# A change to a kernel

A Trainium2 kernel in raw Bass. Each change is traced through the code before it is run; then its result is given, and at the end why.

## The inputs

From the reference program:

~~~python
kernel_name = 'mk_seq_postln_d2_jaxref_r8_17a64d'
~~~

The reference program's inputs, by name, type and shape:

~~~text
L0_attn_x: float32 [8, 512, 128]
L0_attn_Wk: float32 [128, 128]
L0_attn_Wq: float32 [128, 128]
L0_attn_Wv: float32 [128, 128]
L0_attn_Wo: float32 [128, 128]
L0_attn_bo: float32 [128]
L0_attn_kln_g: float32 [8]
L0_attn_kln_b: float32 [8]
L0_attn_qln_g: float32 [8]
L0_attn_qln_b: float32 [8]
L0_ffn_gamma_x: float32 [128]
L0_ffn_gamma_slot: float32 [128]
L0_ffn_slot_embeds: float32 [8, 64, 128]
L0_ffn_w1: float32 [128, 512]
L0_ffn_w2: float32 [512, 128]
L1_attn_Wq: float32 [128, 128]
L1_attn_Wk: float32 [128, 128]
L1_attn_Wv: float32 [128, 128]
L1_attn_Wb: float32 [128, 16]
L1_attn_Wo: float32 [128, 128]
L1_attn_ln1: float32 [128]
L1_attn_ln2: float32 [128]
L1_attn_Wg: float32 [128, 512]
L1_attn_Wu: float32 [128, 512]
L1_attn_Wd: float32 [512, 128]
L1_ffn_w1_w: float32 [512, 128]
L1_ffn_w1_s: float32 [512]
L1_ffn_w2_w: float32 [512, 128]
L1_ffn_w2_s: float32 [512]
L1_ffn_h1_w: float32 [512, 512]
L1_ffn_h1_s: float32 [512]
L1_ffn_h2_w: float32 [512, 512]
L1_ffn_h2_s: float32 [512]
L1_ffn_w3_w: float32 [128, 512]
L1_ffn_w3_s: float32 [128]
~~~

## The kernel

This version passes the check below. Parts that the changes do not touch are left out, as marked.

~~~python
from contextlib import ExitStack
import numpy as np
import concourse.bass as bass
from concourse import mybir
F32 = mybir.dt.float32
F32R = mybir.dt.float32r
BF16 = mybir.dt.bfloat16
I32 = mybir.dt.int32
ALU = mybir.AluOpType
ACT = mybir.ActivationFunctionType
X = mybir.AxisListType.X
P = 128
B, S, D = 8, 512, 128
NT = S // P
NH, HD = 16, 8
NG = NH // 4
NE, NS = 8, 64
N = NE * NS
HID = 512
HC = HID // P
QW = 3 * D + NH
CH = 4
TS = 64
# ... lines 24 to 29 stand in the diff
RSQRT_SEED = 1597463007.0
RSQRT_SCALE = 64.0 / 9
CREDIT = 1
class Handoff:
    def __init__(self, ready, taken, banks, uses):
        self.ready, self.taken, self.banks = ready, taken, banks
        self.order = [u for u, _ in uses]
        self.engine = dict(uses)
        self.total = {e: sum(x == e for _, x in uses) for e in taken}
# ... lines 39 to 58 left out
class Ring:
# ... lines 60 to 65 left out
    def wait_free(self, pe, use, now, before):
# ... lines 67 to 72 left out
class Order:
    def __init__(self, eng, done, per, i, first):
        self.eng, self.sem, self.base, self.n, self.first, self.per = eng, done, i * per, 0, first, per
        self.between = None
    def mark(self, ins):
        ins.then_inc(self.sem, 1)
        self.n += 1
# ... lines 80 to 85 left out
    def step(self, ins):
        self.mark(ins)
        self.complete()
    def end(self, name):
        assert self.n == self.per, (name, self.n, self.per)
def build(nc, A, out, taps=None):
    ctx = ExitStack()
    with ctx:
        def sb(name, shape, dt=F32):
            return ctx.enter_context(nc.sbuf_tensor(name, shape, dt))
        def sem(name):
            return ctx.enter_context(nc.semaphore(name))
        ps = ctx.enter_context(nc.psum_tensor("ps", [P, 8, 512], F32))
# ... lines 99 to 129 left out
        f_s = sb("f_s", [P, 4, HC])
# ... lines 131 to 139 left out
            def take(self, *shape):
                n = int(np.prod(shape))
                ap = arena[:, self.at:self.at + n]
                self.at += n
                assert self.at <= ARENA, self.at
                if len(shape) == 2:
                    return ap.rearrange("p (a b) -> p a b", a=shape[0])
                if len(shape) == 3:
                    return ap.rearrange("p (a b c) -> p a b c", a=shape[0], b=shape[1])
                if len(shape) == 4:
                    return ap.rearrange("p (a b c d) -> p a b c d", a=shape[0], b=shape[1], c=shape[2])
                return ap
# ... lines 152 to 209 left out
        c2 = Carve()
        mix = c2.take(2, 3 * HD, TS)
        beta = c2.take(2, TS)
        x2t = [c2.take(4, D) for _ in range(2)]
# ... lines 214 to 218 left out
        k_d = c2.take(2, HD, TS)
        k_c = c2.take(TS, HD)
        q_c = c2.take(2, TS, HD)
        wu = [c2.take(TS, 2 * HD) for _ in range(2)]
        gram = c2.take(NC, 6)
        pairs_m = c2.take(NC, 6, HD)
        fold_m = pairs_m.rearrange("p c n d -> p (c n d)")
# ... lines 226 to 235 stand in the diff
        o_c = c2.take(HD, TS)
        o_T = c2.take(S)
        hn = c2.take(4, D)
        hn_T = c2.take(S)
        h1 = c2.take(4, D)
        y3 = c2.take(4, D)
        y4 = c2.take(4, D)
# ... lines 243 to 246 left out
        x3 = [c2.take(4, D) for _ in range(2)]
        x3_T = c2.take(S)
        x4 = c2.take(4, D)
        gate = c2.take(2, S)
        up = c2.take(2, S)
# ... lines 252 to 263 left out
        pool_done, act_done, dve_done = sem("pool_done"), sem("act_done"), sem("dve_done")
        x_loaded = sem("x_loaded")
        x_biased = sem("x_biased")
        f_ready, f_act, f_dve = sem("f_ready"), sem("f_act"), sem("f_dve")
        g_ready, g_act, tail_done = sem("g_ready"), sem("g_act"), sem("tail_done")
        pv_ready, pv_act = sem("pv_ready"), sem("pv_act")
        t_ready, t_act, t_dve = sem("t_ready"), sem("t_act"), sem("t_dve")
        n_ready, n_act, n_dve = sem("n_ready"), sem("n_act"), sem("n_dve")
        moe_done, rec_done = sem("moe_done"), sem("rec_done")
        qk_squared, qk_normed = sem("qk_squared"), sem("qk_normed")
        split_done, split_stored, rep_loaded, max_placed = (
            sem("split_done"), sem("split_stored"), sem("rep_loaded"), sem("max_placed"))
        s_ready, s_taken = sem("s_ready"), sem("s_taken")
        p_arrived, p_causal = sem("p_arrived"), sem("p_causal")
        p_ready, p_taken = sem("p_ready"), sem("p_taken")
        x1_ready, xr_ready, top_ready, inv_ready = sem("x1_ready"), sem("xr_ready"), sem("top_ready"), sem("inv_ready")
        x2_ready, proj_stored = sem("x2_ready"), sem("proj_stored")
        beta_ready = sem("beta_ready")
        v_placed, front_done = sem("v_placed"), sem("front_done")
        att_ready = sem("att_ready")
        x2_loaded = [sem("x2_loaded_even"), sem("x2_loaded_odd")]
# ... lines 285 to 290 stand in the diff
        gated1, gated2 = sem("gated1"), sem("gated2")
        qk_made, qkd_done, om_made, om_summed = sem("qk_made"), sem("qkd_done"), sem("om_made"), sem("om_summed")
        ln3_done, ln4_done, hn_done = sem("ln3_done"), sem("ln4_done"), sem("hn_done")
        l_loaded = [sem("l_loaded_even"), sem("l_loaded_odd")]
        l_squared, l_kb = sem("l_squared"), sem("l_kb")
        scan_done = sem("scan_done")
# ... lines 297 to 303 stand in the diff
        V = Handoff(pv_ready, {"act": pv_act}, [6], [(f"pvT{g}", "act") for g in range(NG)])
        N1 = Handoff(n_ready, {"act": n_act, "dve": n_dve}, [],
                     [(f"pv{g}", "dve") for g in range(NG)] + [("aT", "act"), ("ao", "dve"), ("x1T", "act")])
        T = Handoff(t_ready, {"act": t_act, "dve": t_dve}, [],
                    [(f"L{t}", "act") for t in range(NT)] + [(f"M{t}", "act") for t in range(4)]
                    + [(f"cT{t}", "act") for t in range(NT)] + [(f"dT{t}", "dve") for t in range(4)]
                    + [("sn", "act"), ("slots", "act")] + [(f"h{c}", "act") for c in range(HC)]
                    + [("pr", "act"), ("mo", "dve")])
        G = Handoff(g_ready, {"act": g_act}, [], [("x2T", "act")] + [(f"c{t}", "act") for t in range(NT)])
# ... lines 313 to 315 left out
                                (T, "dT2"), (T, "dT3"), (T, "sn"), (N1, "pv1"), (T, "slots"), (T, "h0"), (T, "h1"),
                                (T, "h2"), (N1, "pv2"), (T, "h3"), (T, "pr"), (N1, "pv3"), (T, "mo"), (N1, "aT"), (G, "x2T"),
                                (N1, "ao"), (G, "c0"), (G, "c1"), (G, "c2"), (G, "c3"), (N1, "x1T"), (F, "nmT")])
        A1 = Handoff(a1_ready, {"act": a1_act, "dve": a1_dve}, [],
                     [("wo", "dve"), ("hT", "act")] + [(f"{n}{c}", "act") for c in range(HC) for n in "gu"]
                     + [("fT", "act"), ("fo", "dve"), ("x3T", "act")])
# ... lines 322 to 332 stand in the diff
            per = {0: 4, 1: 2}.get(it, 1)
            for g0 in range(0, NG, per):
                for pr in range(2):
                    x_units.append((it, pr, list(range(g0, g0 + per))))
        NX = len(x_units)
        p_units = [(g, jt, pr) for g in range(NG) for jt in range(NT) for pr in range(2)]
# ... lines 339 to 354 left out
        def _(sp):
# ... lines 356 to 392 left out
            def load_x(b, first=False):
                if not first:
                    sp.wait_ge(x_biased, CREDIT + b)
                    sp.wait_ge(f_ready, CREDIT + F.filled("xT", b - 1))
                sp.dma_start(xb, A["L0_attn_x"][bass.ds(b, 1), :, :].rearrange("o (t p) d -> p (o t) d", p=P)) \
                    .then_inc(x_loaded, 16)
            def replicate(b):
                sp.wait_ge(split_done, CREDIT + b + 1)
                for rep, j, parts in ((q_rep, 0, (0, 0, 1)), (k_rep, 1, (0, 1, 0))):
                    for c, part in enumerate(parts):
                        sp.dma_start(rep[:, c, :, :], hilo[:, j, part, :].bitcast(F32)).then_inc(split_stored, 16)
                sp.wait_ge(split_stored, CREDIT + (b + 1) * 96)
                sp.wait_ge(p_ready, CREDIT + b * len(p_units))
                for rep, dst in ((q_rep, qr), (k_rep, kr)):
                    sp.dma_start(dst[:, :, :].bitcast(F32), rep.rearrange("(g h) c d t -> (h c d) g t", g=NG)) \
                        .then_inc(rep_loaded, 16)
            def place_maxima(b):
                sp.wait_ge(f_dve, CREDIT + F.emptied("nmT", b))
                for g in range(NG):
                    sp.dma_start(qr[24:P:32, g, :].bitcast(F32), nm_T[4 * g:4 * g + 4, :]) \
                        .then_inc(max_placed, 16)
            def store(b):
                sp.wait_ge(beta_ready, CREDIT + b + 1)
                sp.dma_start(proj_d[:, bass.ds(b, 1), :, :].rearrange("j o p t -> p (j o) t"), proj) \
                    .then_inc(proj_stored, 16)
                sp.dma_start(beta_d[bass.ds(b, 1), :, :].rearrange("o h t -> (o h) t"), beta_s) \
                    .then_inc(proj_stored, 16)
# ... lines 420 to 470 left out
            def step(load, mlp, done, h, further=False):
                if load is not None:
                    load_mix(load, h)
                if mlp is not None:
                    turn_o(mlp, not further)
                if done is not None:
                    store_x4(done)
                if mlp is not None:
                    sp.wait_ge(a1_dve, CREDIT + A1.emptied("fo", mlp))
                    if load is not None:
                        load_x2(load - 1, 1 - h)
# ... lines 482 to 502 left out
            sp.wait_ge(stored, CREDIT + N2 * 32)
        @block.gpsimd
        def _(g):
# ... lines 506 to 520 left out
            def squares(b):
                g.wait_ge(f_act, CREDIT + F.emptied(f"qkv{NT - 1}", b))
                g.wait_ge(qk_normed, CREDIT + b)
                g.tensor_tensor(qk_sq, qk, qk, ALU.mult).then_inc(qk_squared, 1)
            def low_parts(b):
                g.wait_ge(f_act, CREDIT + F.emptied("kT", b))
                g.tensor_tensor(hilo[:, :, 1, :], qk_T, hilo[:, :, 0, :].bitcast(F32), ALU.subtract) \
                    .then_inc(split_done, 1)
            def place_v(b):
                g.wait_ge(pv_ready, CREDIT + b * len(V.order))
                g.tensor_tensor(v_aug[:, :, :, 0:HD], v_new.rearrange("p t (h d) -> p t h d", d=HD),
                                v_aug[:, :, :, HD:HD + 1].broadcast_to([P, NT, NH, HD]), ALU.mult).then_inc(v_placed, 1)
            def add_bias(b):
                g.wait_ge(x_loaded, CREDIT + (b + 1) * 16)
                g.wait_ge(x1_ready, CREDIT + b)
                g.tensor_tensor(xbo, xb, bias_o[:, :].unsqueeze(1).broadcast_to([P, NT, D]), ALU.add) \
                    .then_inc(x_biased, 1)
            def causal(b, gg, jt):
                g.wait_ge(p_taken, CREDIT + b * len(p_units) + gg * PU + 2 * jt + 2)
                g.sem_inc(p_arrived, 1)
                block = prob[:, gg % 2, :, p_off[jt]:p_off[jt] + P]
                g.affine_select(out=block, in_=block, compare_op=ALU.is_ge, fill=0.0, base=0,
                                pattern=[[0, 4], [1, P]], channel_multiplier=-1).then_inc(p_causal, 1)
# ... lines 544 to 563 left out
            g.wait_ge(proj_stored, CREDIT + B * 48)
            def squares2(t, h):
                g.wait_ge(l_loaded[h], CREDIT + (t - h) * 32 + 64)
                g.wait_ge(norms_done, CREDIT + t * DVE_NORMS)
                g.tensor_tensor(l_sq, mix[:, h, 0:2 * HD, :], mix[:, h, 0:2 * HD, :], ALU.mult).then_inc(l_squared, 1)
            def normalise(t, h):
                g.wait_ge(norms_done, CREDIT + (t + 1) * DVE_NORMS)
# ... lines 571 to 573 left out
                g.tensor_tensor(k_c, by_time(1), along(r_k), ALU.mult).then_inc(l_kb, 1)
                g.tensor_tensor(wu[h][:, :, 0:HD], by_time(1), along(r_beta), ALU.mult).then_inc(l_kb, 1)
                g.tensor_tensor(wu[h][:, :, HD:2 * HD], by_time(2), along(beta[:, h, :]), ALU.mult).then_inc(l_kb, 1)
                g.tensor_tensor(k_d[:, h, :, :], mix[:, h, HD:2 * HD, :], r_k.unsqueeze(1).broadcast_to([P, HD, TS]),
                                ALU.mult).then_inc(l_kb, 1)
                g.tensor_tensor(q_c[:, h, :, :], by_time(0), along(r_q), ALU.mult).then_inc(l_kb, 1)
            def score_products(t, h):
                g.wait_ge(l_kb, CREDIT + (t + 1) * 5)
                g.wait_ge(qkd_done, CREDIT + t)
                qc = q_c[:, h, :, :].rearrange("p (c j) d -> p c j d", j=CH)
                kc = k_c.rearrange("p (c j) d -> p c j d", j=CH)
                for r, at in PAIRS:
                    last = g.tensor_tensor(qk_m[:, :, at:at + r + 1, :], kc[:, :, 0:r + 1, :],
                                           qc[:, :, r, :].unsqueeze(2).broadcast_to([P, NC, r + 1, HD]), ALU.mult)
                last.then_inc(qk_made, 1)
# ... lines 589 to 595 stand in the diff
                _, at = PAIRS[r]
                g.tensor_tensor(o_m[half][r][:, :, :, 0:HD], state[h][:, cs, :, :],
                                qc[:, cs, r, :].unsqueeze(2).broadcast_to([P, HALF, HD, HD]), ALU.mult)
                g.tensor_tensor(o_m[half][r][:, :, :, HD:HD + r + 1], u_c[h][:, cs, :, 0:r + 1],
                                qkd[:, h, cs, at:at + r + 1].unsqueeze(2).broadcast_to([P, HALF, HD, r + 1]), ALU.mult) \
                    .then_inc(om_made, 1)
            def gate_ab(t, c):
                if c == 0:
                    g.wait_ge(a2_ready, CREDIT + t * len(A2.order))
                g.wait_ge(a2_act, CREDIT + A2.emptied(f"b{c}", t))
                g.tensor_tensor(hid_a[:, c, :], up[:, c % 2, :], gate[:, c % 2, :], ALU.mult).then_inc(gated2, 1)
            def gate_gu(t, c):
                if c == 0:
                    g.wait_ge(a1_ready, CREDIT + t * len(A1.order))
                g.wait_ge(a1_act, CREDIT + A1.emptied(f"u{c}", t))
                g.tensor_tensor(hid_g[:, c, :], up[:, c % 2, :], gate[:, c % 2, :], ALU.mult).then_inc(gated1, 1)
            def normalise_h(t, h):
                g.wait_ge(h_done, CREDIT + (t + 1) * DVE_H)
                g.tensor_tensor(hn, h1, st_h[:, 5, :].unsqueeze(2).broadcast_to([P, 4, D]), ALU.mult).then_inc(hn_done, 1)
                g.tensor_tensor(x2t[h], x2t[h], h1, ALU.add).then_inc(x2_added, 1)
            def step(scan, after, mlp, last, h):
                for c in range(2):
                    if last is not None:
                        gate_ab(last, c)
                for c in range(4):
                    if mlp is not None:
                        out_products(mlp, 1 - h, 1, c)
                    if last is not None and c < 2:
                        gate_ab(last, c + 2)
                if scan is not None:
                    score_products(scan, h)
                if after is not None:
                    squares2(after, 1 - h)
                    normalise(after, 1 - h)
                if mlp is not None:
                    normalise_h(mlp, 1 - h)
                    for c in range(HC):
                        gate_gu(mlp, c)
                if scan is not None:
                    for r in range(CH):
                        out_products(scan, h, 0, r)
# ... lines 637 to 648 left out
        def _(pe):
# ... lines 650 to 668 left out
            def transpose_x(b, turn):
                pe.wait_ge(x_loaded, CREDIT + (b + 1) * 16)
                transposes("xT", turn, [xb[:, t, :] for t in range(NT)]).then_inc(f_ready, 1)
            def project_qkv(b, turn, t):
                pe.wait_ge(f_act, CREDIT + F.emptied("xT", b))
                pe.matmul(fill(f"qkv{t}", turn)[:, 0:3 * D], xT[:, t * P:(t + 1) * P], w_qkv[:, :],
                          start=True, stop=True).then_inc(f_ready, 1)
            def transpose_qk(b, turn):
                pe.wait_ge(qk_normed, CREDIT + b + 1)
                transposes("qT", turn, [qk_n[:, t, 0:D] for t in range(NT)]).then_inc(f_ready, 1)
                transposes("kT", turn, [qk_n[:, t, D:2 * D] for t in range(NT)]).then_inc(f_ready, 1)
# ... lines 680 to 701 left out
            def scores(b, gg, jt):
                for k in range(gg * PU + 2 * jt, gg * PU + 2 * jt + 2):
                    _, _, pr = p_units[k]
# ... lines 705 to 791 left out
            def slot(b, moe, front, tail, before):
                now = {h: i for h, i in ((N1, b), (T, moe), (F, front), (G, tail)) if i is not None}
# ... lines 794 to 891 left out
            now = slot(0, None, 1, None, first[0])
            now = slot(1, 0, 2, None, now)
            now = slot(2, 1, 3, 0, now)
            with pe.Fori(0, B - 4) as i:
                slot(i + 3, i + 2, i + 4, i + 1, {N1: i + 2, T: i + 1, F: i + 3, G: i})
            now = slot(B - 1, B - 2, None, B - 3, {N1: B - 2, T: B - 3, F: B - 1, G: B - 4})
            now = slot(None, B - 1, None, B - 2, now)
# ... lines 899 to 966 left out
            def step(mlp, last, h, before):
                now = {hand: t for hand, t in ((A1, mlp), (A2, last)) if t is not None}
                turn = (now, before)
                if last is not None:
                    gates_ab(last, turn)
                    for k in range(HC):
                        layer_m(last, turn, k)
                    layer_n(last, turn, 0)
                    layer_n(last, turn, 1)
                if mlp is not None:
                    project_o(mlp, turn)
                if last is not None:
                    layer_n(last, turn, 2)
                if mlp is not None:
                    turn_h(mlp, turn)
                    gates_gu(mlp, turn)
                    mlp_out(mlp, turn)
                if last is not None:
                    layer_n(last, turn, 3)
                if mlp is not None:
                    turn_f(mlp, turn)
                if last is not None:
                    last_out(last, turn)
                    turn_y(last, turn)
                if mlp is not None:
                    turn_x3(mlp, turn, 1 - h)
                return now
            now = step(0, None, 1, {})
            now = step(1, 0, 0, now)
            now = step(2, 1, 1, now)
# ... lines 997 to 999 left out
            now = step(7, 6, 0, {A1: 6, A2: 5})
            step(None, 7, 1, now)
        @block.scalar
        def _(act):
# ... lines 1004 to 1013 left out
            def take(R, use, b, dst, src, func=ACT.Copy, **kw):
                act.wait_ge(R.ready, CREDIT + R.filled(use, b))
                bank = ring.bank(use) if use in ring.place else R.bank(use)
                return act.activation(dst, src(ps[:, bank, :]), func, **kw)
# ... lines 1018 to 1062 left out
            def take_gathered(b):
                act.wait_ge(inv_ready, CREDIT + b + 1)
                for c in range(4):
                    r = take(T, "sn", b, slots_n[:, c, :], lambda p: p[:, c * P:(c + 1) * P], ACT.Identity,
                             scale=z_inv[:, 1, c:c + 1])
# ... lines 1068 to 1073 left out
            def take_expert_out(b):
                take(T, "pr", b, done_e, lambda p: p.rearrange("p (c s) -> p c s", c=4)).then_inc(t_act, 1)
            def take_att(b):
                take(N1, "aT", b, act_T, lambda p: p).then_inc(n_act, 1)
            def take_x2(b):
                take(G, "x2T", b, x2T, lambda p: p).then_inc(g_act, 1)
            def take_projections(b):
                act.wait_ge(proj_stored, CREDIT + b * 48)
                for j in range(3):
                    take(G, f"c{j}", b, proj[:, j, :], lambda p: p, ACT.Silu).then_inc(g_act, 1)
                take(G, "c3", b, beta_s, lambda p: p[0:NH, :], ACT.Tanh, scale=0.5).then_inc(g_act, 1)
            def take_x1(b):
                take(N1, "x1T", b, x1T, lambda p: p).then_inc(n_act, 1)
# ... lines 1087 to 1151 left out
            def take2(H, use, t, dst, src=lambda p: p, func=ACT.Copy, **kw):
                act.wait_ge(H.ready, CREDIT + H.filled(use, t))
                return act.activation(dst, src(ps[:, ring2.bank(use), :]), func, **kw)
            def take_gu(t, last):
                for c in range(HC):
                    if c >= 2:
                        act.wait_ge(gated1, CREDIT + t * HC + c - 1)
                    elif last is not None:
# ... lines 1160 to 1173 stand in the diff
                take2(A2, f"n{c}", t, hid_n[:, c, :], func=ACT.Gelu, scale=f_s[:, 3, c:c + 1]).then_inc(a2_act, 1)
            def square_h(t):
                act.wait_ge(h_added, CREDIT + t + 1)
                for j in range(4):
                    r = act.activation(hn[:, j, :], h1[:, j, :], ACT.Square, accum_out=st_h[:, 1, j:j + 1])
                r.then_inc(h_squared, 1)
            def apply_norm(dst, y, s):
                for j in range(4):
                    r = act.activation(dst[:, j, :], y[:, j, :], ACT.Identity, scale=s[:, 3, j:j + 1], bias=s[:, 5, j:j + 1])
                return r
            def apply_x3(t, h):
                act.wait_ge(ln3_done, CREDIT + (t + 1) * DVE_LN)
                apply_norm(x3[h], y3, st3).then_inc(x3_ready, 1)
            def apply_x4(t):
# ... lines 1188 to 1196 stand in the diff
                    apply_x4(done)
# ... lines 1198 to 1204 stand in the diff
                        take_n(last, c)
                    take2(A2, "yT", last, y_T).then_inc(a2_act, 1)
                if mlp is not None:
# ... lines 1208 to 1221 stand in the diff
            def rsqrt_steps(o, y, x, t):
                yield o.mark(v.tensor_scalar(y.bitcast(I32), x.bitcast(I32), -0.5, RSQRT_SEED, ALU.mult, ALU.add))
                yield o.mark(v.tensor_tensor(t, y, y, ALU.mult))
                yield o.mark(v.scalar_tensor_tensor(t, t, -0.5, x, ALU.mult, ALU.mult))
                yield o.mark(v.scalar_tensor_tensor(y, t, 1.5, y, ALU.add, ALU.mult))
                yield o.mark(v.tensor_tensor(t, y, y, ALU.mult))
                yield o.mark(v.tensor_tensor(t, t, x, ALU.mult))
                yield o.mark(v.scalar_tensor_tensor(t, t, -10.0 / 3, t, ALU.add, ALU.mult))
                yield o.mark(v.scalar_tensor_tensor(y, t, 5.0, y, ALU.add, ALU.mult))
            def rsqrt(o, y, x, t):
                for _ in rsqrt_steps(o, y, x, t):
                    o.complete()
            def norm_stats(o, y, stats, s, n):
                for t in range(n):
                    o.mark(v.bn_stats(stats[:, t, :], y[:, t, :]))
# ... lines 1237 to 1276 left out
            v.tensor_copy(w_out[:, :], ps[:, 0, 3 * D:4 * D]).then_inc(w_taken, 1)
            v.wait_ge(w_ready, 2)
            v.tensor_scalar(slot_T[:, :], ps[:, 1, :], gamma_s[:, 0:1], None, ALU.mult).then_inc(w_taken, 1)
# ... lines 1280 to 1289 left out
            def norms(b, between=None):
                o = Order(v, front_done, DVE_FRONT, b, CREDIT)
                o.between = between
                v.wait_ge(qk_squared, CREDIT + b + 1)
# ... lines 1294 to 1296 left out
                v.tensor_tensor(qk_n.rearrange("p t (g d) -> p (t g) d", d=HD),
                                qk.rearrange("p t (g d) -> p (t g) d", d=HD),
                                qk_r.unsqueeze(2).broadcast_to([P, P, HD]), ALU.mult).then_inc(qk_normed, 1)
                o.end('DVE_FRONT')
            def maximum(b, k):
                it, pr, gs = x_units[k]
                v.wait_ge(s_ready, CREDIT + b * NX + k + 1)
# ... lines 1304 to 1333 left out
            def take_dispatch(b, c):
                v.tensor_copy(disp[:, :, c * P:(c + 1) * P],
                              arrived(T, f"dT{c}", b).rearrange("p (t n) -> p t n", t=NT)).then_inc(t_dve, 1)
            def attend(b, g):
                pv = arrived(N1, f"pv{g}", b).rearrange("p (t h d) -> p t h d", t=NT, h=4)
                v.reciprocal(rec, pv[:, :, :, HD]).then_inc(rec_done, 1)
                v.wait_ge(rec_done, CREDIT + b * NG + g + 1)
                if g == 0:
                    v.wait_ge(n_ready, CREDIT + b * len(N1.order))
                v.tensor_tensor(att[:, :, g * 32:(g + 1) * 32].rearrange("p t (h d) -> p t h d", d=HD),
                                pv[:, :, :, 0:HD], rec.unsqueeze(3).broadcast_to([P, NT, 4, HD]),
                                ALU.mult).then_inc(n_dve, 1)
                v.wait_ge(n_dve, CREDIT + N1.emptied(f"pv{g}", b))
            def take_combined(b):
                v.tensor_tensor(y_moe, arrived(T, "mo", b).rearrange("p (t d) -> p t d", d=D),
                                z_inv[:, 0, :].unsqueeze(2).broadcast_to([P, NT, D]), ALU.mult).then_inc(t_dve, 1)
                v.wait_ge(t_dve, CREDIT + T.emptied("mo", b))
                v.tensor_tensor(y_moe, y_moe, x1, ALU.add).then_inc(moe_done, 1)
            def residual(b, front):
# ... lines 1353 to 1361 left out
                v.wait_ge(x_biased, CREDIT + b + 1)
                v.tensor_tensor(y1, arrived(N1, "ao", b).rearrange("p (t d) -> p t d", d=D), xbo, ALU.add).then_inc(n_dve, 1)
                v.wait_ge(n_dve, CREDIT + N1.emptied("ao", b))
                o.between = lambda: reduce_to(min(reduced + 1, X1))
                layer_norm(o, x1, y1, bn1, s, NT).then_inc(x1_ready, 1)
                v.wait_ge(x1_ready, CREDIT + b + 1)
# ... lines 1368 to 1374 left out
                scaled(xr, x1, s[:, 6, :], NT).then_inc(xr_ready, 1)
                reduce_to(NX)
                o.end('DVE1')
            def slot(b, moe, front, tail):
# ... lines 1379 to 1386 left out
                if moe is not None:
                    for _ in tops:
                        pass
                    v.wait_ge(t_act, CREDIT + T.emptied("M3", moe))
                    v.reciprocal(z_inv, z_sum).then_inc(inv_ready, 1)
# ... lines 1392 to 1402 left out
                if moe is not None:
                    v.wait_ge(inv_ready, CREDIT + moe + 1)
# ... lines 1405 to 1415 left out
            slot(0, None, 1, None)
            slot(1, 0, 2, None)
            slot(2, 1, 3, 0)
            with v.Fori(0, B - 4) as i:
                slot(i + 3, i + 2, i + 4, i + 1)
            slot(B - 1, B - 2, None, B - 3)
# ... lines 1422 to 1428 stand in the diff
                return ps[:, ring2.bank(use), :]
            def norms_qk(t, h, o):
                v.wait_ge(l_squared, CREDIT + t + 1)
                v.wait_ge(l_kb, CREDIT + t * 5)
                o.step(v.tensor_reduce(l_var, l_sq.rearrange("p (w d) t -> p w t d", w=2), X, ALU.add))
                o.step(v.tensor_scalar(l_var, l_var, 1e-6, RSQRT_SCALE, ALU.add, ALU.mult))
                rsqrt(o, l_r, l_var, l_t)
                o.mark(v.tensor_tensor(r_beta, l_r[:, TS:2 * TS], beta[:, h, :], ALU.mult))
                o.end('DVE_NORMS')
            def scan(t, h, o):
                v.wait_ge(l_kb, CREDIT + (t + 1) * 5)
                kc = k_c.rearrange("p (c j) d -> p c j d", j=CH)
                kt = k_d[:, h, :, :].rearrange("p d (c j) -> p c d j", j=CH)
                wc = wu[h].rearrange("p (c j) w -> p c j w", j=CH)
                for r in range(1, CH):
                    at = r * (r - 1) // 2
                    o.mark(v.tensor_tensor(pairs_m[:, :, at:at + r, :], kc[:, :, 0:r, :],
                                           wc[:, :, r, 0:HD].unsqueeze(2).broadcast_to([P, NC, r, HD]), ALU.mult))
                yield
                yield o.mark(v.tensor_reduce(gram, pairs_m, X, ALU.add))
                yield o.mark(v.tensor_tensor(fold, wc[:, :, 0, :], gram[:, :, 0:1].broadcast_to([P, NC, 2 * HD]), ALU.mult))
                yield o.mark(v.tensor_tensor(wc[:, :, 1, :], wc[:, :, 1, :], fold, ALU.subtract))
                for r in range(2, CH):
                    at = r * (r - 1) // 2
                    tv = fold_m[:, 0:NC * 2 * HD * r].rearrange("p (c w j) -> p c w j", c=NC, j=r)
                    yield o.mark(v.tensor_tensor(tv, wc[:, :, 0:r, :].rearrange("p c j w -> p c w j"),
# ... lines 1455 to 1471 stand in the diff
                    o.settle()
                    if next(steps, o) is o:
                        return
            def sum_out(t, half, r):
                if half == 0:
                    v.wait_ge(o_stored, CREDIT + t * 16)
                v.wait_ge(om_made, CREDIT + t * 8 + 4 * half + r + 1)
                oc = o_c.rearrange("p v (c j) -> p c j v", j=CH)
                v.tensor_reduce(oc[:, half * HALF:(half + 1) * HALF, r, :], o_m[half][r][:, :, :, 0:HD + r + 1], X, ALU.add) \
                    .then_inc(om_summed, 1)
            def sum_scores(t, h):
                v.wait_ge(qk_made, CREDIT + t + 1)
                v.tensor_reduce(qkd[:, h, :, :], qk_m, X, ALU.add).then_inc(qkd_done, 1)
            def residual_h(t, h, o):
                s = st_h
                v.wait_ge(x2_loaded[h], CREDIT + (t - h) * 16 + 32)
                v.tensor_tensor(h1, arrived2(A1, "wo", t).rearrange("p (b d) -> p b d", d=D), x2t[h], ALU.add).then_inc(h_added, 1)
                v.wait_ge(h_squared, CREDIT + t + 1)
                v.tensor_scalar(s[:, 2, :], s[:, 1, :], RSQRT_SCALE / D, RSQRT_SCALE * 1e-6, ALU.mult, ALU.add) \
                    .then_inc(a1_dve, 1)
                v.wait_ge(a1_dve, CREDIT + A1.emptied("wo", t))
                rsqrt(o, s[:, 5, :], s[:, 2, :], s[:, 4, :])
                o.end('DVE_H')
            def centred(o, s):
                o.mark(v.scalar_tensor_tensor(s[:, 5, :], s[:, 0, :], -1.0, s[:, 3, :], ALU.mult, ALU.mult))
            def norm_x3(t, h, o):
                v.wait_ge(x2_added, CREDIT + t + 1)
                v.wait_ge(x3_ready, CREDIT + t)
                v.tensor_tensor(y3, arrived2(A1, "fo", t).rearrange("p (b d) -> p b d", d=D), x2t[h], ALU.add).then_inc(a1_dve, 1)
                v.wait_ge(a1_dve, CREDIT + A1.emptied("fo", t))
                norm_stats(o, y3, bn2, st3, 4)
                centred(o, st3)
                o.end('DVE_LN')
            def norm_x4(t, h, o):
                v.wait_ge(x4_ready, CREDIT + t)
                v.tensor_tensor(y4, arrived2(A2, "y", t).rearrange("p (b d) -> p b d", d=D), x3[h], ALU.add).then_inc(a2_dve, 1)
                v.wait_ge(a2_dve, CREDIT + A2.emptied("y", t))
                norm_stats(o, y4, bn4, st4, 4)
                centred(o, st4)
                o.end('DVE_LN')
            def step(scanned, after, mlp, last, h):
                further = lambda n: None
                if scanned is not None:
                    o_scan = Order(v, scan_done, DVE_SCAN, scanned, CREDIT)
                    steps = scan(scanned, h, o_scan)
                    further = lambda n: advance(o_scan, steps, n)
                def order(done, per, t, beside):
                    o = Order(v, done, per, t, CREDIT)
                    if beside:
                        o.between = lambda: further(1)
                    return o
                further(W_PAIRS)
                if mlp is not None:
                    for r in range(CH):
                        sum_out(mlp, 1, r)
                        further(1)
                if scanned is not None:
                    sum_scores(scanned, h)
                if after is not None:
                    norms_qk(after, 1 - h, order(norms_done, DVE_NORMS, after, True))
                further(W_H)
                if mlp is not None:
                    residual_h(mlp, 1 - h, order(h_done, DVE_H, mlp, False))
# ... lines 1535 to 1546 stand in the diff
            step(1, 2, 0, None, 1)
            with v.Fori(0, 2) as i:
                step(2 * i + 2, 2 * i + 3, 2 * i + 1, 2 * i, 0)
                step(2 * i + 3, 2 * i + 4, 2 * i + 2, 2 * i + 1, 1)
            step(6, 7, 5, 4, 0)
            step(7, None, 6, 5, 1)
# ... lines 1553 to 1567 stand in the diff
_OUTS = [((B, S, D), "float32")]
def kernel(**inputs):
    import concourse.bacc as bacc
    from concourse.bass_utils import run_bass_kernel_spmd
    nc = bacc.Bacc("TRN2", target_bir_lowering=False, num_devices=1)
    arrays, args = {}, {}
    for name, value in inputs.items():
# ... lines 1575 to 1582 left out
~~~

## The check

Each version is built for the chip and then run in the instruction-level simulator with its race detector on. The run must end, and the outputs must be finite and agree with the reference within bounds. A version can fail by a data race, a semaphore race, a deadlock, NaN or inf, wrong values, a read of memory that it has not written, or a refusal by the build. The simulator fills memory that was never written with NaN and refuses most reads of bytes that still belong to an earlier tile.

## Change 1, to the kernel above

~~~diff
--- before.py
+++ after.py
@@ -24,6 +24,7 @@
 N2 = S // TS
 NC = TS // CH
 HALF = NC // 2
+QUARTER = NC // 4
 PAIRS = [(r, r * (r + 1) // 2) for r in range(CH)]
 LN_EPS = 1e-5
 MASK = -1e30
@@ -226,10 +227,12 @@
         fold = slot_T[:, 0:NC * 2 * HD].rearrange("p (c w) -> p c w", c=NC)
         qk_m = c2.take(NC, 10, HD)
         qkd = c2.take(2, NC, 10)
-        state = [c2.take(NC + 1, HD, HD) for _ in range(2)]
+        state = [c2.take(NC, HD, HD) for _ in range(2)]
         u_c = [e_w[:, h * HID:(h + 1) * HID].rearrange("p (c v j) -> p c v j", v=HD, j=CH) for h in range(2)]
         w_s = c2.take(HD, CH, HD)
-        ws_sum = c2.take(HD, CH)
+        live = [ps[:, 6 + k, 0:QUARTER * HD * HD].rearrange("p (c v d) -> p c v d", v=HD, d=HD) for k in range(2)]
+        live_u = [ps[:, 6 + k, QUARTER * HD * HD:QUARTER * HD * (HD + CH)].rearrange("p (c v j) -> p c v j", v=HD, j=CH)
+                  for k in range(2)]
         k_u = c2.take(HD, HD, CH)
         ku_sum = c2.take(HD, HD)
         o_m = [[c2.take(HALF, HD, HD + CH) for _ in range(CH)] for _ in range(2)]
@@ -285,6 +288,7 @@
         norms_done, x2_added = sem("norms_done"), sem("x2_added")
         h_done = sem("h_done")
         h_added, h_squared = sem("h_added"), sem("h_squared")
+        hist_kept = sem("hist_kept")
         o_stored, o_loaded = sem("o_stored"), sem("o_loaded")
         a1_ready, a1_act, a1_dve = sem("a1_ready"), sem("a1_act"), sem("a1_dve")
         a2_ready, a2_act, a2_dve = sem("a2_ready"), sem("a2_act"), sem("a2_dve")
@@ -297,7 +301,7 @@
         x3_ready, x4_ready, stored = sem("x3_ready"), sem("x4_ready"), sem("stored")
         setup_dve = sem("setup_dve")
         setup_pool = sem("setup_pool")
-        counted = [g_ready, g_act, tail_done, scan_done, f_ready, f_act, f_dve, pv_ready, pv_act, v_placed, front_done, x_loaded, x_biased, t_ready, t_act, t_dve, n_ready, n_act, n_dve, moe_done, rec_done, qk_squared, qk_normed, split_done, split_stored, rep_loaded, max_placed, s_ready, s_taken, p_ready, p_taken, p_causal, x1_ready, xr_ready, top_ready, inv_ready, x2_ready, proj_stored, beta_ready, l_squared, l_kb, norms_done, x2_added, h_done, a1_ready, a1_act, a1_dve, a2_ready, a2_act, a2_dve, gated1, gated2, qk_made, qkd_done, om_made, om_summed, ln3_done, ln4_done, hn_done, x3_ready, x4_ready, stored, dve_done, *l_loaded, *x2_loaded, h_added, h_squared, o_stored, o_loaded]
+        counted = [g_ready, g_act, tail_done, scan_done, f_ready, f_act, f_dve, pv_ready, pv_act, v_placed, front_done, x_loaded, x_biased, t_ready, t_act, t_dve, n_ready, n_act, n_dve, moe_done, rec_done, qk_squared, qk_normed, split_done, split_stored, rep_loaded, max_placed, s_ready, s_taken, p_ready, p_taken, p_causal, x1_ready, xr_ready, top_ready, inv_ready, x2_ready, proj_stored, beta_ready, l_squared, l_kb, norms_done, x2_added, h_done, a1_ready, a1_act, a1_dve, a2_ready, a2_act, a2_dve, gated1, gated2, qk_made, qkd_done, om_made, om_summed, ln3_done, ln4_done, hn_done, x3_ready, x4_ready, stored, dve_done, *l_loaded, *x2_loaded, h_added, h_squared, o_stored, o_loaded, hist_kept]
         F = Handoff(f_ready, {"act": f_act, "dve": f_dve}, [],
                     [("xT", "act")] + [(f"qkv{t}", "act") for t in range(NT)]
                     + [("qT", "act"), ("kT", "act"), ("nmT", "dve")])
@@ -322,11 +326,11 @@
         A2 = Handoff(a2_ready, {"act": a2_act, "dve": a2_dve}, [],
                      [(f"{n}{c}", "act") for c in range(HC) for n in "ab"]
                      + [(f"{n}{c}", "act") for n in "mn" for c in range(HC)] + [("yT", "act"), ("y", "dve")])
-        turns2 = ([(A2, f"{n}{c}", 4 + (2 * c + j) % 4) for c in range(HC) for j, n in enumerate("ab")]
-                  + [(A2, f"m{c}", c) for c in range(HC)] + [(A2, f"n{c}", 4 + c) for c in range(HC)]
-                  + [(A1, "wo", 0), (A1, "hT", 1)]
-                  + [(A1, f"{n}{c}", (2 + 2 * c + j) % 4) for c in range(HC) for j, n in enumerate("gu")]
-                  + [(A1, "fT", 2), (A1, "fo", 3), (A2, "yT", 0), (A2, "y", 1), (A1, "x3T", 2)])
+        turns2 = ([(A2, f"{n}{c}", (2 * c + j) % 4) for c in range(HC) for j, n in enumerate("ab")]
+                  + [(A2, "m0", 4), (A2, "m1", 5), (A2, "m2", 0), (A2, "m3", 1)]
+                  + [(A2, "n0", 2), (A2, "n1", 3), (A2, "n2", 4), (A2, "n3", 5), (A1, "wo", 0), (A1, "hT", 1)]
+                  + [(A1, f"{n}{c}", j) for c in range(HC) for j, n in enumerate("gu")]
+                  + [(A1, "fT", 0), (A1, "fo", 1), (A2, "yT", 0), (A2, "y", 5), (A1, "x3T", 4)])
         ring2 = Ring(None, [(hand, use) for hand, use, _ in turns2], {use: bank for _, use, bank in turns2})
         x_units = []
         for it in range(NT):
@@ -589,7 +593,7 @@
             def out_products(t, h, half, r):
                 cs = slice(half * HALF, (half + 1) * HALF)
                 if r == 0:
-                    g.wait_ge(scan_done, CREDIT + t * DVE_SCAN + (SCAN_HALF if half == 0 else DVE_SCAN - 3))
+                    g.wait_ge(hist_kept, CREDIT + t * 4 + 2 * half + 2)
                     g.wait_ge(om_summed, CREDIT + t * 8)
                     g.wait_ge(qkd_done, CREDIT + t + 1)
                 qc = q_c[:, h, :, :].rearrange("p (c j) d -> p c j d", j=CH)
@@ -1160,14 +1164,13 @@
                         act.wait_ge(gated2, CREDIT + last * HC + c + 3)
                     take2(A1, f"g{c}", t, gate[:, c % 2, :], func=ACT.Silu).then_inc(a1_act, 1)
                     take2(A1, f"u{c}", t, up[:, c % 2, :]).then_inc(a1_act, 1)
-            def take_ab(t):
-                for c in range(HC):
-                    if c >= 2:
-                        act.wait_ge(gated2, CREDIT + t * HC + c - 1)
-                    else:
-                        act.wait_ge(gated1, CREDIT + t * HC + c + 3)
-                    take2(A2, f"a{c}", t, gate[:, c % 2, :], func=ACT.Silu, scale=f_s[:, 0, c:c + 1]).then_inc(a2_act, 1)
-                    take2(A2, f"b{c}", t, up[:, c % 2, :], func=ACT.Identity, scale=f_s[:, 1, c:c + 1]).then_inc(a2_act, 1)
+            def take_ab(t, c):
+                if c >= 2:
+                    act.wait_ge(gated2, CREDIT + t * HC + c - 1)
+                else:
+                    act.wait_ge(gated1, CREDIT + t * HC + c + 3)
+                take2(A2, f"a{c}", t, gate[:, c % 2, :], func=ACT.Silu, scale=f_s[:, 0, c:c + 1]).then_inc(a2_act, 1)
+                take2(A2, f"b{c}", t, up[:, c % 2, :], func=ACT.Identity, scale=f_s[:, 1, c:c + 1]).then_inc(a2_act, 1)
             def take_m(t, c):
                 take2(A2, f"m{c}", t, hid_b[:, c, :], func=ACT.Gelu, scale=f_s[:, 2, c:c + 1]).then_inc(a2_act, 1)
             def take_n(t, c):
@@ -1188,9 +1191,22 @@
                 act.wait_ge(ln4_done, CREDIT + (t + 1) * DVE_LN)
                 act.wait_ge(stored, CREDIT + t * 32)
                 apply_norm(x4, y4, st4).then_inc(x4_ready, 1)
-            def step(mlp, last, done, h):
+            def keep_history(t, h, q):
+                act.wait_ge(scan_done, CREDIT + t * DVE_SCAN + SCAN_PAIRS + 6 * QUARTER * (q + 1))
+                cs = slice(q * QUARTER, (q + 1) * QUARTER)
+                act.activation(state[h][:, cs, :, :], live[q % 2], ACT.Copy)
+                act.activation(u_c[h][:, cs, :, :], live_u[q % 2], ACT.Copy).then_inc(hist_kept, 1)
+            def step(scanned, mlp, last, done, h):
                 if last is not None:
-                    take_ab(last)
+                    for c in range(3):
+                        take_ab(last, c)
+                if mlp is not None:
+                    keep_history(mlp, 1 - h, 2)
+                if last is not None:
+                    take_ab(last, 3)
+                if mlp is not None:
+                    keep_history(mlp, 1 - h, 3)
+                if last is not None:
                     for c in range(HC):
                         take_m(last, c)
                 if done is not None:
@@ -1198,7 +1214,13 @@
                 if mlp is not None:
                     square_h(mlp)
                     take2(A1, "hT", mlp, hn_T).then_inc(a1_act, 1)
+                if scanned is not None:
+                    keep_history(scanned, h, 0)
+                if mlp is not None:
                     take_gu(mlp, last)
+                if scanned is not None:
+                    keep_history(scanned, h, 1)
+                if mlp is not None:
                     take2(A1, "fT", mlp, f_T).then_inc(a1_act, 1)
                 if last is not None:
                     for c in range(HC):
@@ -1208,14 +1230,15 @@
                     apply_x3(mlp, 1 - h)
                     take2(A1, "x3T", mlp, x3_T).then_inc(a1_act, 1)
             act.wait_ge(proj_stored, CREDIT + B * 48)
-            step(0, None, None, 1)
-            step(1, 0, None, 0)
-            step(2, 1, 0, 1)
+            step(0, None, None, None, 0)
+            step(1, 0, None, None, 1)
+            step(2, 1, 0, None, 0)
+            step(3, 2, 1, 0, 1)
             with act.Fori(0, 2) as i:
-                step(2 * i + 3, 2 * i + 2, 2 * i + 1, 0)
-                step(2 * i + 4, 2 * i + 3, 2 * i + 2, 1)
-            step(7, 6, 5, 0)
-            step(None, 7, 6, 1)
+                step(2 * i + 4, 2 * i + 3, 2 * i + 2, 2 * i + 1, 0)
+                step(2 * i + 5, 2 * i + 4, 2 * i + 3, 2 * i + 2, 1)
+            step(None, 7, 6, 5, 0)
+            step(None, None, 7, 6, 1)
             apply_x4(7)
         @block.vector
         def _(v):
@@ -1422,7 +1445,7 @@
             slot(None, B - 1, None, B - 2)
             slot(None, None, None, B - 1)
             v.wait_ge(proj_stored, CREDIT + B * 48)
-            v.memset(state[1][:, NC, :, :], 0.0).then_inc(setup_dve, 1)
+            v.memset(live[0][:, 0, :, :], 0.0).then_inc(setup_dve, 1)
             v.wait_ge(setup_dve, DVE_SETUP + 1)
             def arrived2(H, use, t):
                 v.wait_ge(H.ready, CREDIT + H.filled(use, t))
@@ -1455,17 +1478,20 @@
                                                  gram[:, :, at:at + r].unsqueeze(2).broadcast_to([P, NC, 2 * HD, r]), ALU.mult))
                     yield o.mark(v.tensor_reduce(fold, tv, X, ALU.add))
                     yield o.mark(v.tensor_tensor(wc[:, :, r, :], wc[:, :, r, :], fold, ALU.subtract))
-                yield o.mark(v.tensor_copy(state[h][:, 0, :, :], state[1 - h][:, NC, :, :]))
                 for c in range(NC):
+                    now, now_u, at = live[c // QUARTER % 2], live_u[c // QUARTER % 2], c % QUARTER
+                    after = live[(c + 1) // QUARTER % 2]
                     yield o.mark(v.tensor_tensor(w_s, wc[:, c, :, 0:HD].unsqueeze(1).broadcast_to([P, HD, CH, HD]),
-                                                 state[h][:, c, :, :].unsqueeze(2).broadcast_to([P, HD, CH, HD]), ALU.mult))
-                    yield o.mark(v.tensor_reduce(ws_sum, w_s, X, ALU.add))
-                    yield o.mark(v.tensor_tensor(u_c[h][:, c, :, :], wc[:, c, :, HD:2 * HD].rearrange("p j v -> p v j"),
-                                                 ws_sum, ALU.subtract))
-                    yield o.mark(v.tensor_tensor(k_u, u_c[h][:, c, :, :].unsqueeze(2).broadcast_to([P, HD, HD, CH]),
+                                                 now[:, at, :, :].unsqueeze(2).broadcast_to([P, HD, CH, HD]), ALU.mult))
+                    yield o.mark(v.tensor_reduce(now_u[:, at, :, :], w_s, X, ALU.add))
+                    yield o.mark(v.tensor_tensor(now_u[:, at, :, :], wc[:, c, :, HD:2 * HD].rearrange("p j v -> p v j"),
+                                                 now_u[:, at, :, :], ALU.subtract))
+                    yield o.mark(v.tensor_tensor(k_u, now_u[:, at, :, :].unsqueeze(2).broadcast_to([P, HD, HD, CH]),
                                                  kt[:, c, :, :].unsqueeze(1).broadcast_to([P, HD, HD, CH]), ALU.mult))
                     yield o.mark(v.tensor_reduce(ku_sum, k_u, X, ALU.add))
-                    yield o.mark(v.tensor_tensor(state[h][:, c + 1, :, :], state[h][:, c, :, :], ku_sum, ALU.add))
+                    if at == QUARTER - 1:
+                        v.wait_ge(hist_kept, CREDIT + t * 4 + c // QUARTER)
+                    yield o.mark(v.tensor_tensor(after[:, (c + 1) % QUARTER, :, :], now[:, at, :, :], ku_sum, ALU.add))
                 o.end('DVE_SCAN')
             def advance(o, steps, n):
                 for _ in range(n):
@@ -1535,12 +1561,13 @@
                 further(W_F)
                 if mlp is not None:
                     norm_x3(mlp, 1 - h, order(ln3_done, DVE_LN, mlp, False))
+                if last is not None:
+                    norm_x4(last, h, order(ln4_done, DVE_LN, last, True))
                 if scanned is not None:
+                    further(W_S)
                     for r in range(CH):
                         sum_out(scanned, 0, r)
                         further(1)
-                if last is not None:
-                    norm_x4(last, h, order(ln4_done, DVE_LN, last, True))
                 further(DVE_SCAN)
             norms_qk(0, 0, Order(v, norms_done, DVE_NORMS, 0, CREDIT))
             step(0, 1, None, None, 0)
@@ -1553,15 +1580,15 @@
             step(None, None, 7, 6, 0)
             step(None, None, None, 7, 1)
 QK_TURNED = (1, 3)
-W_PAIRS, W_H, W_F = 13, 5, 36
+W_PAIRS, W_H, W_F, W_S = 12, 5, 36, 2
 W_FIRST = 4 + 4 + 1 + 2 + 1 + 1
 W_REST = 2 + 2 + 2 + 4 + 2 + 2 + 2 + 2 + 4
 DVE_SETUP = 21
 DVE_FRONT = 10
 DVE_TAIL = 34
 DVE1 = 34
-DVE_SCAN = 109
-SCAN_HALF = 13 + 6 * HALF - 3
+DVE_SCAN = 108
+SCAN_PAIRS = DVE_SCAN - 6 * NC
 DVE_NORMS = 11
 DVE_LN = 20
 DVE_H = 8
~~~

### Trace

1. The hunks, in order.
- `QUARTER = NC // 4`: S=512, TS=64, CH=4 give NC=16, HALF=8, QUARTER=4.
- Carve: `state` loses its 17th slot, `ws_sum` goes, and `live`/`live_u` become views of PSUM banks 6 and 7.
- New semaphore `hist_kept`, added to `counted`.
- `turns2`: phase-two uses move to banks 0 to 5.
- Pool `out_products` waits on `hist_kept` instead of `scan_done`.
- ACT: `take_ab` is split per chunk; `keep_history` is new; `step` takes `scanned`, and its calls are renumbered.
- DVE: the memset targets `live[0]`; the scan runs in PSUM; `norm_x4` moves before the half-0 `sum_out`, with `further(W_S)` between.
- Constants: W_PAIRS 13 to 12, W_S=2, DVE_SCAN 108, SCAN_PAIRS=12.

2. Sizes. `live` takes 4*64=256 floats and `live_u` 4*32=128, ending at 384 of the 512 in a bank. All are fp32. What `c2` takes from the arena gets smaller.

3. Legality of the DVE operands. The Trainium skill on PSUM allows a VectorE instruction only one tensor input from PSUM. `w_s` reads `wc` (SBUF) and `now`; the subtract reads `wc` and `now_u`; `k_u` reads `now_u` and `kt` (SBUF); the update reads `now` and `ku_sum` (SBUF). There is one PSUM input each, and ACT and DVE may both use PSUM. The in-place subtract has identical input and output patterns. Pool reads only the SBUF copies `state` and `u_c`.

4. Does ACT collide with DVE in bank 6 or 7? `keep_history(t,q)` waits for SCAN_PAIRS+24(q+1) marks, which is the completed update of chunk 4q+3. From there DVE works in the other bank. Its first return to bank 6+q%2 is the update at c=4q+7, behind `hist_kept >= CREDIT + t*4 + q + 1`, so quarter q has been copied. For c=3 the wait is 4t, covering quarter 3 of the previous tile in bank 7. At c=15 the wait is 4t+3, quarter 2 in bank 6, and the write is `live[0][:,0]`, the next tile's seed. Closed by that wait. The increment rides on the second of two ACT instructions, on an engine whose queue the skill calls strict FIFO.

5. First reads. `live[0][:,0]` is memset before tile 0; each later slot is written by the preceding update, and each `now_u` by its reduce. ACT copies slots 0 to 3 after all are written. Closed.

6. PE banks, compared with emission order. Bank 0: a0, a2, m2, wo, g0..g3, fT, yT. Bank 1: b0, b2, m3, hT, u0..u3, fo. Bank 2: a1, a3, n0. Bank 3: b1, b3, n1. Bank 4: m0, n2, x3T. Bank 5: m1, n3, y. The `step` on PE issues each bank's uses in that order. `Ring.wait_free` is left out. Banks 6 and 7 have no PE use in phase two.

7. Renumbered ACT calls. The sequence is (0,-,-,-,0), (1,0,-,-,1), (2,1,0,-,0), (3,2,1,0,1), the loop for scanned 4..7, then (-,7,6,5,0) and (-,-,7,6,1). Tile parity equals h for `scanned` and 1-h for `mlp` everywhere. Each tile keeps quarters 0,1 in one step and 2,3 in the next. Consistent.

8. Does Pool's `hist_kept` wait lock with `take_ab`? Pool runs `gate_ab` 0 and 1, then `out_products(mlp, 1-h, 1, 0)` waits for 4t+4. ACT needs gated2 only to 2 for `take_ab(last, 3)`, then does `keep_history(mlp, 1-h, 3)`. No cycle there.

9. Overwriting `state[h]` two tiles later: Pool's half-1 read raises `om_made`, DVE's `sum_out` waits for it, and the next scan's marks follow. Closed through `scan_done`.

10. Mark counts. The pairs make 3 marks before a bare `yield`; then gram, fold and subtract make 3, r=2 and r=3 make 6: 12 marks, 10 yields. The chunks add 96 marks: 108, matching DVE_SCAN. The update of chunk c is yield 10+6(c+1).

11. Does DVE get far enough before a wait that needs ACT? In ACT's `step`, `keep_history(scanned, h, 1)` stands before `take2(A1, "fT", mlp, f_T)`. It waits for 12+48=60 marks, so yield 58 (update of c=7). DVE reaches `norm_x3`, which waits in `arrived2(A1, "fo", t)`, only after `further(W_PAIRS)`, four `further(1)`, the advances beside `norms_qk`, `further(W_H)` and `further(W_F)`. `residual_h` has `beside` False and advances nothing.

12. Middle trip, step 3: 12+4+5+36=57, plus those from `norms_qk`, whose two `o.step` and eight `rsqrt` completions call `between`. `Order.complete` is left out, but one such call suffices for 58. Quarter 0 needs yield 34, also passed before `norm_x3`, so the middle steps can proceed. Step 0 has no `mlp` on DVE or ACT, so nothing blocks.

13. Last scan: DVE `step(7, None, 6, 5, 1)`. `after` is None, so `norms_qk` and its advances are absent. The total is exactly 12+4+5+36=57. `advance` does one `next` per count, so the last operation issued is yield 57, `ku_sum` of c=7. Marks: 12+47=59 of tile 7, one short of 60.

14. Can anything else move it? DVE then enters `norm_x3(6, ...)`. ACT's matching call is `step(2i+5, ...)` at i=1: scanned 7, mlp 6. It is held at `scan_done >= CREDIT + 7*108 + 60`, with 7*108+59 as the most DVE has given. Beyond `CREDIT`, only the scan on DVE increments `scan_done`. ACT has not taken fT of tile 6, so `f_T` is not written, and PE's `turn_f`, which issues after `mlp_out` and layer n3 and turns that tile into `fo`, has no input. The body of `turn_f` is left out, but `fT` before `fo` in A1's order and the `f_T` destination fix this link. DVE's next advances lie after `norm_x3`. The cycle is DVE on fo, PE on fT's copy, ACT on mark 60, DVE. It does not depend on timing.

15. Remaining place: `norm_x4` before `sum_out` takes y after `fo`, and `further(W_S)` follows; neither is reached in the step that stalls, and neither can break the cycle.

16. Weighing: PSUM sharing, operands, first writes and parities hold. The forecast fault is the advance budget in the step without `norms_qk`: 57 against 58, which leaves ACT and DVE waiting on each other at tile 7 on every schedule. A deadlock is expected.

Verdict before the run: it deadlocks (chance of passing: 5 in 100).

### Result

The version deadlocked.

~~~text
DeadlockException: Deadlock detected!
simulate(): machine quiescent with 19 timeline(s) still parked — deadlock:
  core 0 I-1075: parked on SemWait { wait: SyncWait { sync_type: semaphore, id: 157, ant_name: Some("hist_kept"), wait_mode: sem_ge_imm, wait_value: Some(31), wait_reg: None }, receive_overhead_ns: 8 }
  core 0 I-11182: parked on SemWait { wait: SyncWait { sync_type: semaphore, id: 160, ant_name: Some("a1_ready"), wait_mode: sem_ge_imm, wait_value: Some(91), wait_reg: None }, receive_overhead_ns: 7 }
  core 0 I-365: parked on SemWait { wait: SyncWait { sync_type: semaphore, id: 162, ant_name: Some("a1_dve"), wait_mode: sem_ge_imm, wait_value: Some(15), wait_reg: None }, receive_overhead_ns: 0 }
[cut]
~~~

## Trying a fix

Steps 13 and 14 found it. `a1_ready` 91 is DVE's wait for tile 6's `fo`, `a1_dve` 15 SP's for its emptying, `hist_kept` 31 Pool's for tile 7's first half; the rest is cut. One advance is missing; `W_F` supplies it directly before `norm_x3`.

~~~diff
--- before.py
+++ after.py
@@ -1581,5 +1581,5 @@
             step(None, None, None, 7, 1)
 QK_TURNED = (1, 3)
-W_PAIRS, W_H, W_F, W_S = 12, 5, 36, 2
+W_PAIRS, W_H, W_F, W_S = 12, 5, 37, 2
 W_FIRST = 4 + 4 + 1 + 2 + 1 + 1
 W_REST = 2 + 2 + 2 + 4 + 2 + 2 + 2 + 2 + 4
~~~

The last scan now issues 12+4+5+37=58 advances before `norm_x3`, giving 60 marks and releasing quarter 1. The added update waits only for quarter 0, which ACT copies after `hT`, already reachable past `residual_h`. `DVE_SCAN` stays 108. Later waits at chunks 11 and 15 follow `norm_x3`, and no new cycle shows there. The remaining risk is a race or bank-order fault that the deadlock hid, partly in left-out helpers; passing is likely. Chance of passing: 86 in 100.

The patched version passed the check.

The run confirms that one advance more lets tile 7 through and that no second fault lay behind the deadlock in the simulator; the patched version was not run on a chip. The patch cures the fault and keeps the whole change. It gives up a little freedom: where a scan runs beside `norm_x3`, one more scan operation precedes it. In DVE's `step(7, None, 6, 5, 1)` the budget is now exactly the 58 advances needed, with no margin.

## Why change 1 failed

The deciding rule is in the code: engines that run their instructions in order stop for good when each wait needs an increment issued behind another wait. Before the change, no printed ACT wait ahead of the `fT` copy named `scan_done`, so a short budget on DVE could not hold up that copy. A chip would hang too (not run), since the cycle does not depend on timing.

The trace in hindsight. The forecast was right, and steps 13 and 14 decided it. The message bears out the DVE end of step 14's link through `fo`; the part printed does not show ACT's wait on `scan_done`. Step 12's claim that the middle steps proceed fits a stall only at tile 7. Step 6 rested on `Ring.wait_free`, and steps 12 and 14 partly on `Order.complete` and `turn_f`, all left out; the patched version, which keeps the new banks, supports step 6 in the simulator only.

To carry over. When an engine's copy is made to wait on marks of a hand-interleaved stream, recount the marks issued before each blocking wait in every call, especially the last one, where an optional part that also advanced the stream is absent.
